# A change to a kernel

A Trainium2 kernel in raw Bass. Each change is traced through the code before it is run; then its result is given, and at the end why.

## The inputs

From the reference program:

~~~python
kernel_name = 'mk_gnn_resnorm_d2_gnn_r8_6b7390'
~~~

The reference program's inputs, by name, type and shape:

~~~text
x: float32 [1250, 512]
src: int32 [21250]
dst: int32 [21250]
edge_weight: float32 [21250]
node_vec1: float32 [1250, 1]
L0_gnn_f_w1: float32 [64, 16]
L0_gnn_f_b1: float32 [16]
L0_gnn_f_w2: float32 [16, 16]
L0_gnn_f_b2: float32 [16]
L0_gnn_s1_w: float32 [4, 16, 512]
L0_gnn_s1_b: float32 [4, 512]
L0_gnn_b1_w: float32 [4, 16, 512]
L0_gnn_b1_b: float32 [4, 512]
L0_gnn_wq: float32 [4, 512, 512]
L0_gnn_bq: float32 [4, 512]
L0_gnn_wk: float32 [4, 512, 512]
L0_gnn_bk: float32 [4, 512]
L0_gnn_wv: float32 [4, 512, 512]
L0_gnn_bv: float32 [4, 512]
L0_gnn_wo: float32 [4, 512, 512]
L0_gnn_bo: float32 [4, 512]
L0_gnn_s2_w: float32 [4, 16, 512]
L0_gnn_s2_b: float32 [4, 512]
L0_gnn_b2_w: float32 [4, 16, 512]
L0_gnn_b2_b: float32 [4, 512]
L0_gnn_m_w1: float32 [4, 512, 512]
L0_gnn_m_b1: float32 [4, 512]
L0_gnn_m_w2: float32 [4, 512, 512]
L0_gnn_m_b2: float32 [4, 512]
L1_gnn_weight: float32 [512, 512]
~~~

## The kernel

This version passes the check below. Parts that the changes do not touch are left out, as marked.

~~~python
from contextlib import ExitStack
import concourse.bass as bass
from concourse import mybir
ALU = mybir.AluOpType
ACT = mybir.ActivationFunctionType
AX = mybir.AxisListType
F32 = mybir.dt.float32
F32R = mybir.dt.float32r
BF16 = mybir.dt.bfloat16
F16 = mybir.dt.float16
I32 = mybir.dt.int32
P = 128
N = 1250
NT = -(-N // P)
NP = NT * P
LAST = N - (NT - 1) * P
D = 512
KT = D // P
H = 4
DH = D // H
LAYERS = 4
C16 = 16
# ... lines 23 to 27 left out
GK = 3
GE = GK * P
NG = -(-E // GE)
WIN = 28
SLOT = 128
CHUNK_G = 4
# ... lines 34 to 36 left out
UNROLL_G = 2 * CHUNK_G
# ... lines 38 to 42 left out
SLOTS = 6
STACK = SLOTS * C16 + 4
MB2_AT = 5
AHEAD_PIECES = KT + 2
S1, S2, B1, B2, BV, BO, MB2 = range(7)
KINDS, CKINDS = 7, 4
BIAS_ROWS = 3 * LAYERS * KT
BIG = 3.0e38
COND_PART = (0, 0, 0, 1, 1, 2)
WEIGHT_PART = (0, 1, 2, 0, 1, 0)
# ... lines 53 to 65 stand in the diff
TURN = (6.28125, 2029.0 / 2 ** 20, TWO_PI - 6.28125 - 2029.0 / 2 ** 20)
MAGIC = 1.5 * 2 ** 23
PI_IN = 3.1415925
# ... lines 69 to 79 left out
QKO = KT
MLP1 = QKO + 3 * H
MLP2 = MLP1 + KT
# ... lines 83 to 88 left out
PER = dict(
# ... lines 90 to 99 left out
    piece_hi=4 * H + 2 * KT, piece_split=4 * H + 2 * KT, pads_zero=3,
    bias_cur=1,
)
def build(nc, T, out):
    ctx = ExitStack()
    with ctx:
        def sb(name, shape, dt, c=ctx):
            return c.enter_context(nc.sbuf_tensor(name, shape, dt))
        def sem(name):
            return ctx.enter_context(nc.semaphore(name))
        w_dram = nc.dram_tensor("w_table", [NT, P, N], F32).ap()
        l_dram = nc.dram_tensor("l_table", [NT, P, N], F32).ap()
        w_stack = nc.dram_tensor("w_stack", [SLOTS, C16, CKINDS, LAYERS, D], BF16).ap()
        b_stack = nc.dram_tensor("b_stack", [3, KINDS, LAYERS, D], BF16).ap()
        ident = sb("ident", [P, P], F32)
        cstack = sb("cstack", [STACK, NP], BF16)
        stacks = sb("stacks_sb", [STACK, KINDS - 1, D], BF16)
# ... lines 117 to 124 left out
        drop = sb("drop", [P, 1], F32)
        nmax = sb("nmax", [P, 4], F32)
# ... lines 127 to 152 stand in the diff
            x0 = sb("x0", [P, NT, D], F32, fin)
        with ExitStack() as tables:
            CW = sb("CW", [P, 2, NT, N], F32, tables)
# ... lines 156 to 176 left out
        with ExitStack() as prep:
            rest_of_weights = sb("rest_of_weights", [P, V_HEAD], F32, prep)
            with ExitStack() as load:
                iota_i = sb("iota_i", [P, NP], I32, load)
# ... lines 181 to 197 left out
        with ExitStack() as fin:
            z_hi = sb("z_hi", [P, NT, D], F32R, fin)
            z_lo = sb("z_lo", [P, NT, D], F32R, fin)
        v_hi = sb("v_hi", [P, NT, D], F32R)
# ... lines 202 to 207 stand in the diff
                wpart = sb("wpart", [P, 3, NG, GK], BF16, prep)
        with ExitStack() as prep:
            row_part += [sb(f"row_part{i}", [KINDS + CKINDS * C16, LAYERS * D], BF16, prep) for i in (1, 2)]
            bias_rows = sb("bias_rows", [BIAS_ROWS, P], F32, prep)
# ... lines 212 to 218 left out
        with ExitStack() as prep:
# ... lines 220 to 222 left out
            iota_h = sb("iota_h", [P, NP], F16, prep)
# ... lines 224 to 228 left out
        prob = sb("prob", [P, 3, NP], F32)
        ps = ctx.enter_context(nc.psum_tensor("ps", [P, 8 * 512], F32))
        def bank(b, lo=0, hi=512):
            return ps[:, b * 512 + lo:b * 512 + hi]
        S = {name: sem(name) for name in PER}
        piece_in = [sem(f"piece_in{i}") for i in range(2)]
# ... lines 235 to 246 stand in the diff
        a_dist, a_onehot = sem("a_dist"), sem("a_onehot")
        e_win, e_parts, e_onehot, e_sum, e_count, e_chain = (sem(n) for n in ("e_win", "e_parts", "e_onehot", "e_sum", "e_count", "e_chain"))
        g_chain, g_onehot, g_sum = (sem(n) for n in ("g_chain", "g_onehot", "g_sum"))
# ... lines 250 to 256 stand in the diff
        fvar, x0_bn = sem("fvar"), sem("x0_bn")
        pool_passed, dve_passed, act_passed = sem("pool_passed"), sem("dve_passed"), sem("act_passed")
        z_ready, z_hi_done, z_split, pad_zero = (sem(n) for n in ("z_ready", "z_hi_done", "z_split", "pad_zero"))
# ... lines 260 to 266 stand in the diff
            return 7 if name in LATE_VALUES else (4, 7)[JOBS.index(name) % 2]
        def qk_bank(h, c):
# ... lines 269 to 271 left out
        def nt(t):
            return slice(t * P, (t + 1) * P)
        def y_tile(t):
# ... lines 275 to 281 stand in the diff
                return (PT[:, 8:10, :].rearrange("p d (j c) -> p j d c", j=2),
                        b.rearrange("p (j d c) -> p j d c", j=2, d=2))
            j, d = ROUNDS[r][0]
            return PT[:, d:d + 4, j * P:(j + 1) * P], b.rearrange("p (d c) -> p d c", d=4)
        def pieces(h, g, r):
# ... lines 287 to 290 left out
            if r == 3 and g == 0:
                return [QKO + 3 * h + 2]
# ... lines 293 to 298 stand in the diff
                return raw, wv_hi[:, n, :], wv_lo[:, n, :]
            if n >= MLP1:
                which, t = divmod(n - MLP1, KT)
                return raw, mw_hi[which][:, t, :], mw_lo[which][:, t, :]
            what = (n - QKO) % 3
            if what == 2:
                return raw, wo_hi[:], wo_lo[:]
            return raw.rearrange("p (t n) -> p t n", t=KT), wqk_hi[:, what], wqk_lo[:, what]
        def store(sp, j):
            n = P if j < NT - 1 else LAST
            sp.wait_ge(res_ready, j + 1)
            sp.dma_start(out[j * P:j * P + n, :], res[0:n, j % 2, :]).then_inc(stored[j % 2], 16)
# ... lines 311 to 318 stand in the diff
                sp.dma_start(dst[0:FULL_G, :], src[0:rows].rearrange("(g e) -> g e", e=GE)).then_inc(loaded, 16)
# ... lines 320 to 328 stand in the diff
            for k, name in enumerate(("s1_w", "s2_w", "b1_w", "b2_w")):
                rows = slice(KINDS + k * C16, KINDS + (k + 1) * C16)
                sp.dma_start(row_raw[rows, :].rearrange("j (l d) -> j l d", l=LAYERS),
                             T["L0_gnn_" + name].rearrange("l j d -> j l d")).then_inc(rows_in, 16)
# ... lines 333 to 340 stand in the diff
            sp.wait_ge(row_parts, 3)
            for i, part in enumerate(WEIGHT_PART):
                for k in range(CKINDS):
                    sp.dma_start(w_stack[i, :, k].rearrange("j l d -> j (l d)"),
                                 row_part[part][KINDS + k * C16:KINDS + (k + 1) * C16, :]).then_inc(stack_out, 16)
            for part in range(3):
                sp.dma_start(b_stack[part].rearrange("k l d -> k (l d)"), row_part[part][0:KINDS, :]).then_inc(stack_out, 16)
            def load_stacks(l, w, b, loaded):
                sp.dma_start(stacks[0:SLOTS * C16, w, :],
                             w_stack[:, :, w, bass.ds(l, 1), :].rearrange("i j k o d -> (i j) k (o d)")).then_inc(loaded, 16)
                sp.dma_start(stacks[SLOTS * C16:SLOTS * C16 + 3, b, :],
                             b_stack[:, b, bass.ds(l, 1), :].rearrange("i k o d -> i k (o d)")).then_inc(loaded, 16)
            def start_rows(l):
# ... lines 354 to 385 stand in the diff
            sp.wait_ge(tables_done, 1)
            for i in range(3):
# ... lines 388 to 400 stand in the diff
            def layer(l, ahead):
                sp.wait_ge(S["m2_ready"], START + l * NT)
                load_stacks(l, slice(S2, CKINDS, 2), slice(S2, CKINDS, 2), stacks2_in)
                sp.dma_start(stacks[SLOTS * C16:SLOTS * C16 + 3, MB2_AT:MB2_AT + 1, :],
                             b_stack[:, MB2:KINDS, bass.ds(l, 1), :].rearrange("i k o d -> i k (o d)")).then_inc(stacks2_in, 16)
# ... lines 406 to 438 left out
        def _(pool):
            pool.memset(src_i[:], -1).then_inc(pre_set, 1)
            pool.memset(nil[:], 0.0).then_inc(iota_set, 1)
            pool.memset(ident[:], 0.0).then_inc(iota_set, 1)
            pool.iota(iota_i[:], [[1, NP]], base=0, channel_multiplier=0).then_inc(iota_set, 1)
# ... lines 444 to 461 stand in the diff
            def link(m):
# ... lines 463 to 501 stand in the diff
                pool.tensor_copy(cparts[:, :, 3, :], c32[:, 1]).then_inc(cond_parts, 1)
                link(pool.tensor_copy(cparts[:, :, 4, :], c32[:, 1]))
                pool.wait_ge(cond_parts, 1)
                link(pool.tensor_tensor(c32[:, 1], c32[:, 1], cparts[:, :, 3, :], ALU.subtract))
                pool.tensor_copy(cparts[:, :, 5, :], c32[:, 1]).then_inc(cond_parts, 1)
# ... lines 507 to 516 stand in the diff
                with pool.If(flag < 1):
                    pool.wait_ge(e_win, c + 1)
# ... lines 519 to 528 left out
            def layer(l, ahead):
# ... lines 530 to 540 left out
                def rest(n, after=0):
                    wait("piece_hi", after * PER["piece_hi"] + n + 1)
                    raw, hi, lo = piece_parts(n)
                    pool.tensor_tensor(lo, raw, hi.bitcast(F32), ALU.subtract).then_inc(S["piece_split"], 1)
# ... lines 545 to 553 left out
                    wait("h_relu", 0)
                    settled()
# ... lines 556 to 561 stand in the diff
                settled()
                for b in range(3):
                    pool.memset(prob[:, b, N:NP], 0.0).then_inc(S["pads_zero"], 1)
# ... lines 565 to 598 left out
            for n in range(2 * NT):
                i = n % 4
                pool.wait_ge(fstats, n + 1)
                pool.tensor_scalar(rs[:, i:i + 1], mv[:, i, 1:2], EPS, None, ALU.add).then_inc(fvar, 1)
                pool.wait_ge(fvar, n + 1)
                pool.tensor_tensor(rs[:, i:i + 1], rs[:, i:i + 1], half[:], ALU.pow).then_inc(frstd, 1)
# ... lines 605 to 612 stand in the diff
            def biases():
                act.wait_ge(bias_turned, 1)
                act.activation(bias_all[:].rearrange("p k l t -> p (k l t)"), bank(7, 0, BIAS_ROWS), ACT.Copy)\
                   .then_inc(bias_copied, 1)
            def row_hi(i):
                if i == 0:
                    act.wait_ge(rows_in, 16 * (KINDS + CKINDS))
                else:
                    act.wait_ge(rchain, i)
# ... lines 622 to 629 stand in the diff
            def silu(i):
                lo, hi = NCHUNKS[i]
                act.wait_ge(hraw, i + 1)
                act.activation(hcond[:, lo:hi], ps[0:C16, (6 + i % 2) * 512:(6 + i % 2) * 512 + hi - lo], ACT.Silu, bias=f_b1[:, 0:1])\
                   .then_inc(hsilu, 1)
            def cond_copy():
                act.wait_ge(cond_raw, 1)
                raw = bank(7, 0, NT * C16).rearrange("p (t c) -> p t c", c=C16)
                act.activation(c32[:, 0], raw, ACT.Copy).then_inc(cond_hi, 1)
                act.activation(cparts[:, :, 0:3, :], raw.unsqueeze(2).to_broadcast([P, NT, 3, C16]), ACT.Copy).then_inc(cond_hi, 1)
            def cond_stack():
                act.wait_ge(cond_turned, 1)
# ... lines 642 to 651 stand in the diff
                for work in between.get(n, ()):
                    work()
                if n % UNROLL_G == DVE_GROUP:
# ... lines 655 to 670 left out
            def log_counts(n):
                t = L_ORDER[n]
                act.activation(CW[:, 0, t, :], CW[:, 0, t, :], ACT.Ln, bias=tiny[:]).then_inc(mask_ln, 1)
                act.wait_ge(mask_ln, 2 * n + 1)
                if n >= 2:
                    act.wait_ge(mask_done, n - 1)
                act.activation(lneg[:, n % 2, :], CW[:, 0, t, :], ACT.Relu, bias=drop[:], scale=ABSENT / 40).then_inc(mask_ln, 1)
            def layer(l, ahead):
                def wait(name, n):
                    act.wait_ge(S[name], START + l * PER[name] + n)
                def y_hi_(n, after=0):
                    t = n % NT
                    wait("y_turned", after * PER["y_turned"] + n + 1)
                    if l == 0 and n < NT and not after:
                        weights_stored(t)
                    act.activation(y_tile(t)[0], bank(5 + n % 2).rearrange("p (k c) -> p k c", k=KT),
                                   ACT.Copy).then_inc(S["y_hi"], 1)
# ... lines 688 to 694 stand in the diff
                        at += hi - lo
                    m.then_inc(S["qk_hi"], 1)
# ... lines 697 to 736 left out
                def piece_hi(n, after=0):
# ... lines 738 to 746 left out
                    raw, hi, _ = piece_parts(n)
# ... lines 748 to 753 left out
                wait("m2_ready", 0)
                wait("bias_cur", 1)
# ... lines 756 to 761 stand in the diff
                        for n in ACT_L_AT.get(t, ()):
                            log_counts(n)
# ... lines 764 to 831 left out
            for j in range(NT):
                for r, (lo, hi) in enumerate(WT_ROUNDS):
# ... lines 834 to 837 left out
                    act.activation(WT_hi[:, j % 2, lo:hi, :], bank(5 + n % 2, 0, (hi - lo) * P).rearrange("p (k c) -> p k c", c=P),
                                   ACT.Copy).then_inc(wt_hi_done, 1)
        @block.vector
# ... lines 841 to 857 stand in the diff
            dve.tensor_copy(ef[:, 2, :], dst_i[:]).then_inc(dst_cast, 1)
            dve.wait_ge(dst_cast, 1)
            link(dve.tensor_reduce(gcol[:, 0:1], ef[:, 2, :], AX.X, ALU.min))
            link(dve.tensor_scalar(gcol[:, 0:1], gcol[:, 0:1], float(N - WIN), None, ALU.min))
            dve.tensor_scalar(ef[:, 1, :], ef[:, 2, :], gcol[:, 0:1], None, ALU.subtract).then_inc(off_made, 1)
            dve.wait_ge(off_made, 1)
            dve.tensor_reduce(gcol[:, 1:2], ef[:, 1, :], AX.X, ALU.max).then_inc(off_made, 1)
            cols = GK * NG
# ... lines 866 to 880 left out
            link(dve.tensor_copy(parts[2], wres[:]))
            turned(2, 3).then_inc(eplan, 1)
            link(dve.tensor_reduce(viol[:], grow[:, 1, :], AX.X, ALU.max))
# ... lines 884 to 889 stand in the diff
                                  iota_h[:, 0:WIN].unsqueeze(1).unsqueeze(1).to_broadcast([P, CHUNK_G, GK, WIN]),
# ... lines 891 to 896 left out
            flag = dve.value_load(grow_i[0:1, NG:NG + 1], min_val=0, max_val=1)
            with dve.If(flag < 1):
                window(0, slice(0, CHUNK_G))
                for j in range(AHEAD):
                    for b in range(GK if j == DVE_GROUP else GK - 1):
# ... lines 902 to 909 stand in the diff
                dve.bn_aggr(mv[:, t, :], bn[:, t % 2, :]).then_inc(S["stats_ready"], 1)
            def groups(i):
                for j in range(UNROLL_G):
                    dve.wait_ge(e_sum, START + i * UNROLL_G + j + 1)
                    base = dve.value_load(grow_i[0:1, bass.ds(i * UNROLL_G + j, 1)], min_val=0, max_val=N - WIN)
                    sums = ps[:, (j % 2) * 3 * 512:(j % 2) * 3 * 512 + NT * SLOT].rearrange("p (t s) -> p t s", s=SLOT)
                    sums = sums[:, :, 0:4 * WIN].rearrange("p t (k w) -> p k t w", k=4)
                    counts = CW[:, 0, :, bass.ds(base, WIN)]
                    weights = CW[:, 1, :, bass.ds(base, WIN)]
                    at = START + i * 3 * UNROLL_G + 3 * j
                    ahead = bass.ds(i * UNROLL_G + j + AHEAD, 1)
                    dve.wait_ge(e_chain, at)
                    dve.tensor_tensor(weights, weights, sums[:, 1], ALU.add).then_inc(e_chain, 1)
                    dve.wait_ge(e_count, START + i * UNROLL_G + j)
                    dve.tensor_tensor(counts, counts, sums[:, 0], ALU.add).then_inc(e_count, 1)
                    dve.wait_ge(e_chain, at + 1)
                    dve.tensor_tensor(weights, weights, sums[:, 2], ALU.add).then_inc(e_chain, 1)
                    sources(j + AHEAD, 0, ahead)
                    dve.wait_ge(e_chain, at + 2)
                    dve.tensor_tensor(weights, weights, sums[:, 3], ALU.add).then_inc(e_chain, 1)
                    sources(j + AHEAD, 1, ahead)
                    if (j + AHEAD) % UNROLL_G == DVE_GROUP:
                        sources(j + AHEAD, 2, ahead)
                    if j == 0:
# ... lines 934 to 948 stand in the diff
                with dve.Fori(0, NT) as s:
                    with dve.Fori(0, NG) as g:
                        for b in range(GK):
                            step = s * NG * GK + g * GK + b
                            dve.wait_ge(g_chain, START + 3 * step)
# ... lines 954 to 963 left out
                            for k in range(2):
                                dst = CW[:, k, bass.ds(s, 1), :].rearrange("p o n -> p (o n)")
# ... lines 966 to 968 left out
            def log_table(n):
                t = L_ORDER[n]
                dve.wait_ge(mask_ln, 2 * n + 2)
                dve.scalar_tensor_tensor(out=CW[:, 0, t, :], in0=CW[:, 0, t, :], scalar=1.0 / SCALE, in1=lneg[:, n % 2, :],
                                         op0=ALU.mult, op1=ALU.subtract).then_inc(mask_done, 1)
# ... lines 974 to 1002 left out
            def layer(l, ahead):
# ... lines 1004 to 1018 left out
                def qk_lo_(h, c):
                    wait("qk_hi", GROUPS * h + c + 1)
                    b, at = qk_bank(h, c), 0
                    for i, first_col, end in QK_PARTS[c]:
                        cols = slice(first_col, end)
# ... lines 1024 to 1049 left out
                def pt_lo_(h, g, r):
# ... lines 1051 to 1053 left out
                    lo, _ = round_view(PT_lo, n, r)
# ... lines 1055 to 1077 left out
                for t in range(2, NT):
# ... lines 1079 to 1081 left out
                        center(t + 2)
                    y_lo_(t)
# ... lines 1084 to 1090 stand in the diff
                    elif t == 3:
                        stats(NT - 1)
# ... lines 1093 to 1176 left out
            def first(l, step):
# ... lines 1178 to 1181 left out
                else:
                    center(step)
                    y_lo_(step - 2)
                    norm(step)
# ... lines 1186 to 1193 stand in the diff
            def flink(m):
                fn[0] += 1
# ... lines 1196 to 1260 left out
        def _(pe):
            def mm(o, a, b, start, stop):
                return pe.matmul(o, a, b, start=start, stop=stop)
# ... lines 1264 to 1268 left out
            cols = GK * NG
# ... lines 1270 to 1282 left out
            pe.wait_ge(off_made, 2)
            for i in range(2):
# ... lines 1285 to 1303 stand in the diff
                    m = mm(o, f_one[:], f_b2[:], False, True)
                m.then_inc(cond_raw, 1)
            def turn_cond():
                pe.wait_ge(cond_parts, 2)
                for t in range(NT):
# ... lines 1309 to 1315 stand in the diff
                for work in between.get(n, ()):
                    work()
                with pe.If(flag < 1):
# ... lines 1319 to 1334 left out
            with pe.Else():
                with pe.Fori(0, NT) as s:
                    with pe.Fori(0, NG) as g:
                        for b in range(GK):
                            step = s * NG * GK + g * GK + b
# ... lines 1340 to 1382 left out
            def layer(l, ahead):
# ... lines 1384 to 1415 left out
                def values(t):
                    wait("y_split", t + 1)
                    job_bank_free(f"v{t}")
                    if t == 0:
                        wait("piece_split", QKO)
                    o = bank(job_bank(f"v{t}"))
                    mm(o, cstack[:, nt(t)], stacks[:, BV, :], True, False)
                    for k in range(KT):
                        m = mm3(o, yT[:, t, 0, k, :], yT[:, t, 1, k, :], wv_hi[:, k, :], wv_lo[:, k, :], False, k == KT - 1)
                    m.then_inc(S["v_ready"], 1)
# ... lines 1426 to 1466 left out
                def project(h, g, j):
# ... lines 1468 to 1475 left out
                    cols = slice(j * P, (j + 1) * P)
# ... lines 1477 to 1669 left out
def kernel(**inputs):
# ... lines 1671 to 1676 left out
    T = {name: nc.dram_tensor(f"in_{name}_dram", a.shape, _mybir.dt.from_np(a.dtype), kind="ExternalInput").ap()
# ... lines 1678 to 1682 left out
~~~

## The check

Each version is built for the chip and then run in the instruction-level simulator with its race detector on. The run must end, and the outputs must be finite and agree with the reference within bounds. A version can fail by a data race, a semaphore race, a deadlock, NaN or inf, wrong values, a read of memory that it has not written, or a refusal by the build. The simulator fills memory that was never written with NaN and refuses most reads of bytes that still belong to an earlier tile.

## Change 1, to the kernel above

~~~diff
--- before.py
+++ after.py
@@ -53,13 +53,18 @@
 START = NT
 GAP = NT * N - 8 * NP
 V_HEAD = NT * N - NT * 2 * D
-ZERO_BY_DMA, ZERO_BY_POOL, ZERO_SOURCE = range(7), (7, 8), NT - 1
+ZERO_BY_DMA, ZERO_SOURCE = range(7), NT - 1
+ZERO_BY_POOL = ((1, 7), (1, 8), (0, 9))
+ZERO_BY_ACT = range(9)
 W_PARTS = ((0, 2), (8, 10), (2, 4), (4, 6), (6, 8))
 L_ORDER = (4, 5, 6, 7, 8, 0, 1, 2, 3, 9)
-L_FIRST = 5
-ACT_L_AT = {1: (2,), 2: (3,), 3: (4,), 4: (5, 6), 5: (7,), 6: (8,), 7: (9,)}
-DVE_L_AT = {2: (2, 3), 3: (4,), 4: (5,), 5: (6,), 6: (7,), 7: (8,), 8: (9,)}
-EARLY_STATS = 3
+L_STORE = (0, 0, 1, 1, 2, 3, 3, 3, 3, 3)
+L_STORES = (2, 2, 1, 5)
+QK_STORES = {0: (0,), 1: (1,), 4: (2,)}
+ACT_L_AT = {2: (3,), 3: (4,), 4: (5, 6), 5: (7,), 6: (8,), 7: (9,)}
+DVE_L_AT = {2: (3,), 3: (4,), 4: (5,), 5: (6,), 6: (7,), 7: (8,), 8: (9,)}
+EARLY_STATS = 5
+HALF = NP // 2
 DVE_GROUP = 0
 ACT_GROUPS = tuple(j for j in range(8) if j != DVE_GROUP)
 TWO_PI = 6.283185307179586
@@ -127,26 +132,26 @@
         rsum = sb("rsum", [P, 4], F32)
         rinv = sb("rinv", [P, 4], F32)
         rnorm = sb("rnorm", [P, 8], F32)
-        f_w1 = sb("f_w1", [64, C16], F32)
+        f_w1 = sb("f_w1", [P, C16], F32)
         f_w2 = sb("f_w2", [C16, C16], F32)
         f_b1 = sb("f_b1", [C16, 1], F32)
         f_b2 = sb("f_b2", [1, C16], F32)
         f_one = sb("f_one", [1, P], F32)
-        fcol = sb("fcol", [64, 3], F32)
-        fcol_i = sb("fcol_i", [64, 1], I32)
+        fcol = sb("fcol", [P, 3], F32)
+        fcol_i = sb("fcol_i", [P, 1], I32)
         with ExitStack() as prep:
             row_raw = sb("row_raw", [KINDS + CKINDS * C16, LAYERS * D], F32, prep)
             row_part = [sb("row_part0", [KINDS + CKINDS * C16, LAYERS * D], BF16, prep)]
         piece = sb("piece", [P, 2, D], F32)
         wqk_hi = sb("wqk_hi", [P, 2, KT, DH], F32R)
+        with ExitStack() as prep:
+            wqk_raw = sb("wqk_raw", [P, 2, KT, DH], F32, prep)
         wqk_lo = sb("wqk_lo", [P, 2, KT, DH], F32R)
         with ExitStack() as prep:
-            sin_a = sb("sin_a", [64, NP], F32, prep)
-            with ExitStack() as after_sines:
-                c32 = sb("c32", [P, 2, NT, C16], F32, after_sines)
-                cparts = sb("cparts", [P, NT, SLOTS, C16], BF16, after_sines)
-            sin_b = sb("sin_b", [64, NP], F32, prep)
-            sin_c = sb("sin_c", [64, NP], F32, prep)
+            sin_a = sb("sin_a", [P, HALF], F32, prep)
+            sin_b = sb("sin_b", [P, HALF], F32, prep)
+            c32 = sb("c32", [P, 2, NT, C16], F32, prep)
+            cparts = sb("cparts", [P, NT, SLOTS, C16], BF16, prep)
             hcond = sb("hcond", [C16, NP], F32, prep)
         x = sb("x", [P, NT, D], F32)
         with ExitStack() as fin:
@@ -202,6 +207,8 @@
         v_lo = sb("v_lo", [P, NT, D], F32R)
         with ExitStack() as start_of_layer:
             wv_hi = sb("wv_hi", [P, KT, D], F32R, start_of_layer)
+            with ExitStack() as prep:
+                wv_raw = sb("wv_raw", [P, KT, D], F32, prep)
             wv_lo = sb("wv_lo", [P, KT, D], F32R, start_of_layer)
             with ExitStack() as prep:
                 eT = sb("eT", [P, 4, GK, NG + UNROLL_G], F32, prep)
@@ -235,12 +242,12 @@
         stacks1_in, stacks2_in, bo_in = sem("stacks1_in"), sem("stacks2_in"), sem("bo_in")
         noise_in, f_in, bias_in, x_in, src_in, weight_in, dst_in = (
             sem(n) for n in ("noise_in", "f_in", "bias_in", "x_in", "src_in", "weight_in", "dst_in"))
-        pre_set, rows_in, rchain, row_parts, stack_out, stack_set = (
-            sem(n) for n in ("pre_set", "rows_in", "rchain", "row_parts", "stack_out", "stack_set"))
+        pre_set, rows_in, rchain, row_parts, stack_out, stack_set, ones_set = (
+            sem(n) for n in ("pre_set", "rows_in", "rchain", "row_parts", "stack_out", "stack_set", "ones_set"))
         pchain, dchain, f_set, sin_ready, emb_ready, hraw, hsilu = (
             sem(n) for n in ("pchain", "dchain", "f_set", "sin_ready", "emb_ready", "hraw", "hsilu"))
-        cond_raw, cond_hi, cond_parts, cond_turned, cstack_set, iota_set = (
-            sem(n) for n in ("cond_raw", "cond_hi", "cond_parts", "cond_turned", "cstack_set", "iota_set"))
+        cond_raw, cond_hi, cond_parts, cond_turned, cstack_set, iota_set, iota_cast = (
+            sem(n) for n in ("cond_raw", "cond_hi", "cond_parts", "cond_turned", "cstack_set", "iota_set", "iota_cast"))
         zero_source, zero_dma, zero_pool, zero_act = (sem(n) for n in ("zero_source", "zero_dma", "zero_pool", "zero_act"))
         src_cast, off_made, dst_cast, edges_turned, bias_turned, bias_copied, eplan = (
             sem(n) for n in ("src_cast", "off_made", "dst_cast", "edges_turned", "bias_turned", "bias_copied", "eplan"))
@@ -250,7 +257,7 @@
         tables_done, mask_ln, mask_done = (sem(n) for n in ("tables_done", "mask_ln", "mask_done"))
         w_stored = [sem(f"w_stored{i}") for i in range(len(W_PARTS))]
         x0_in = sem("x0_in")
-        l_stored1, l_stored2 = sem("l_stored1"), sem("l_stored2")
+        l_stored = [sem(f"l_stored{i}") for i in range(len(L_STORES))]
         l_in = [sem(f"l_in{i}") for i in range(LBUFS)]
         lw_in, lw_turned, lw_hi_done, lw_split = (sem(n) for n in ("lw_in", "lw_turned", "lw_hi_done", "lw_split"))
         fchain, fstats, frstd, x1_ready, x1_turned, x1_hi, x1_split = (sem(n) for n in ("fchain", "fstats", "frstd", "x1_ready", "x1_turned", "x1_hi", "x1_split"))
@@ -260,7 +267,7 @@
         wt_in = [sem(f"wt_in{i}") for i in range(3)]
         wt_turned, wt_hi_done, wt_split, agg_ready, agg_added, res_ready = (sem(n) for n in ("wt_turned", "wt_hi_done", "wt_split", "agg_ready", "agg_added", "res_ready"))
         stored = [sem(f"stored{i}") for i in range(2)]
-        counted = [*S.values(), e_sum, e_chain, e_count, g_chain, a_dist, a_onehot]
+        counted_groups = [e_sum, e_chain, e_count, g_chain, a_dist, a_onehot]
         def t_bank(n):
             return 5 + n % 2
         def job_bank(name):
@@ -275,7 +282,7 @@
             return yT[:, t, 0], yT[:, t, 1]
         def y_cols(k, lo, hi):
             return yT[:, lo // P:hi // P, 0, k, :], yT[:, lo // P:hi // P, 1, k, :]
-        NCHUNKS = ((0, 512), (512, 1024), (1024, NP))
+        NCHUNKS = ((0, 512), (512, HALF), (HALF, HALF + 512), (HALF + 512, NP))
         def round_view(PT, n, r):
             b = bank(5 + n % 2)
             if r == 2:
@@ -293,6 +300,8 @@
             if r == 1 and 0 < g < 3 and h < H - 1:
                 return [QKO + 3 * (h + 1) + g - 1]
             return []
+        def first_raw(n):
+            return wv_raw[:, n, :] if n < QKO else wqk_raw[:, n - QKO]
         def piece_parts(n):
             raw = piece[:, n % 2, :]
             if n < QKO:
@@ -311,8 +320,6 @@
         block = ctx.enter_context(nc.Block())
         @block.sync
         def _(sp):
-            for s in counted:
-                sp.sem_inc(s, START)
             sp.wait_ge(pre_set, 2)
             rows = FULL_G * GE
             for dst, src, loaded in ((src_i[:], T["src"], src_in), (dst_i[:], T["dst"], dst_in), (ef[:, 3, :], T["edge_weight"], weight_in)):
@@ -320,9 +327,21 @@
                 sp.dma_start(dst[FULL_G:NG, 0:TAIL_E], src[rows:E].rearrange("(o e) -> o e", o=1)).then_inc(loaded, 16)
             sp.dma_start(dst_i[FULL_G:NG, TAIL_E:GE],
                          T["dst"][E - (GE - TAIL_E):E].rearrange("(o e) -> o e", o=1)).then_inc(dst_in, 16)
+            for s in counted_groups:
+                sp.sem_inc(s, START)
             sp.wait_ge(zero_source, 1)
             for t in ZERO_BY_DMA:
                 sp.dma_start(CW[:, 1, t, :], CW[:, 1, ZERO_SOURCE, :]).then_inc(zero_dma, 16)
+            zeros = CW[:, 1, ZERO_SOURCE, :].bitcast(BF16)
+            sp.dma_start(stacks[0:SLOTS * C16, CKINDS:KINDS - 1, :],
+                         zeros[0:SLOTS * C16, 0:(KINDS - 1 - CKINDS) * D].rearrange("p (k d) -> p k d", d=D)).then_inc(zero_dma, 16)
+            sp.dma_start(stacks[SLOTS * C16:STACK, S2 + 1:KINDS - 1, :],
+                         zeros[SLOTS * C16:STACK, 0:(KINDS - 2 - S2) * D].rearrange("p (k d) -> p k d", d=D)).then_inc(zero_dma, 16)
+            sp.wait_ge(ones_set, 1)
+            sp.dma_start(stacks[SLOTS * C16:STACK, S1:S2 + 1, :],
+                         cstack[SLOTS * C16:STACK, 0:2 * D].rearrange("p (k d) -> p k d", d=D)).then_inc(stack_set, 16)
+            for s in S.values():
+                sp.sem_inc(s, START)
             for i, name in enumerate(("L0_gnn_bq", "L0_gnn_bk", "L0_gnn_m_b1")):
                 rows = slice(i * LAYERS * KT, (i + 1) * LAYERS * KT)
                 sp.dma_start(bias_rows[rows, :], T[name].rearrange("l (t p) -> (l t) p", p=P)).then_inc(bias_in, 16)
@@ -333,8 +352,10 @@
             for k, name in enumerate(("s1_b", "s2_b", "b1_b", "b2_b", "bv", "bo", "m_b2")):
                 sp.dma_start(row_raw[k:k + 1, :], T["L0_gnn_" + name].rearrange("(o l) d -> o (l d)", o=1)).then_inc(rows_in, 16)
             sp.wait_ge(f_set, 2)
-            sp.dma_start(sin_a[:, 0:N], T["node_vec1"].rearrange("n o -> o n").broadcast_to([64, N])).then_inc(noise_in, 16)
-            sp.dma_start(f_w1[:], T["L0_gnn_f_w1"]).then_inc(f_in, 16)
+            noise = T["node_vec1"].rearrange("n o -> o n")
+            for i, (lo, hi) in enumerate(((0, HALF), (HALF, N))):
+                sp.dma_start(sin_a[i * 64:(i + 1) * 64, 0:hi - lo], noise[:, lo:hi].broadcast_to([64, hi - lo])).then_inc(noise_in, 16)
+                sp.dma_start(f_w1[i * 64:(i + 1) * 64, :], T["L0_gnn_f_w1"]).then_inc(f_in, 16)
             sp.dma_start(f_b1[:], T["L0_gnn_f_b1"].rearrange("(c o) -> c o", o=1)).then_inc(f_in, 16)
             sp.dma_start(f_w2[:], T["L0_gnn_f_w2"]).then_inc(f_in, 16)
             sp.dma_start(f_b2[:], T["L0_gnn_f_b2"].rearrange("(o c) -> o c", o=1)).then_inc(f_in, 16)
@@ -354,32 +375,31 @@
                 load_stacks(l, slice(S1, CKINDS, 2), slice(S1, BV + 1, 2), stacks1_in)
             def load_bo(l):
                 sp.dma_start(bo_rows[:], T["L0_gnn_bo"][bass.ds(l, 1), :].broadcast_to([P, D])).then_inc(bo_in, 16)
-            def load_piece(l, n):
-                sp.wait_ge(S["piece_split"], START + l * PER["piece_split"] + n - 1)
-                dst = piece[:, n % 2, :]
+            def piece_rows(l, n):
                 if QKO <= n < MLP1:
                     h, what = divmod(n - QKO, 3)
                     if what < 2:
                         w = T[("L0_gnn_wq", "L0_gnn_wk")[what]]
-                        src = w[bass.ds(l, 1), :, h * DH:(h + 1) * DH].rearrange("o (t p) n -> p (o t) n", p=P)
-                        dst = dst.rearrange("p (t n) -> p t n", t=KT)
-                    else:
-                        src = T["L0_gnn_wo"][bass.ds(l, 1), h * DH:(h + 1) * DH, :].rearrange("o p n -> p (o n)")
-                else:
-                    name, t = ("L0_gnn_wv", n) if n < QKO else (("L0_gnn_m_w1", n - MLP1) if n < MLP2 else ("L0_gnn_m_w2", n - MLP2))
-                    src = T[name][bass.ds(l, 1), t * P:(t + 1) * P, :].rearrange("o p n -> p (o n)")
-                sp.dma_start(dst, src).then_inc(piece_in[n % 2], 16)
-            sp.wait_ge(stack_set, 4)
+                        return w[bass.ds(l, 1), :, h * DH:(h + 1) * DH].rearrange("o (t p) n -> p (o t) n", p=P)
+                    return T["L0_gnn_wo"][bass.ds(l, 1), h * DH:(h + 1) * DH, :].rearrange("o p n -> p (o n)")
+                name, t = ("L0_gnn_wv", n) if n < QKO else (("L0_gnn_m_w1", n - MLP1) if n < MLP2 else ("L0_gnn_m_w2", n - MLP2))
+                return T[name][bass.ds(l, 1), t * P:(t + 1) * P, :].rearrange("o p n -> p (o n)")
+            def load_piece(l, n):
+                sp.wait_ge(S["piece_split"], START + l * PER["piece_split"] + n - 1)
+                dst = piece[:, n % 2, :]
+                if QKO <= n < MLP1 and (n - QKO) % 3 < 2:
+                    dst = dst.rearrange("p (t n) -> p t n", t=KT)
+                sp.dma_start(dst, piece_rows(l, n)).then_inc(piece_in[n % 2], 16)
+            sp.wait_ge(zero_dma, 16 * (len(ZERO_BY_DMA) + 2))
+            sp.wait_ge(stack_set, 16)
             sp.wait_ge(stack_out, 16 * (SLOTS * CKINDS + 3))
             start_rows(0)
-            for n in range(4):
-                load_piece(0, n)
+            for n in range(AHEAD_PIECES):
+                sp.dma_start(first_raw(n), piece_rows(0, n)).then_inc(piece_in[n % 2], 16)
             sp.wait_ge(cond_turned, 1)
             sp.dma_start(x[:, 0:NT - 1, :], T["x"][0:(NT - 1) * P, :].rearrange("(t p) d -> p t d", p=P)).then_inc(x_in, 16)
             sp.wait_ge(f_set, 3)
             sp.dma_start(x[0:LAST, NT - 1, :], T["x"][(NT - 1) * P:N, :]).then_inc(x_in, 16)
-            for n in range(4, AHEAD_PIECES):
-                load_piece(0, n)
             def store_weights(i):
                 lo, hi = W_PARTS[i]
                 sp.dma_start(w_dram[lo:hi].rearrange("t p n -> p t n"), CW[:, 1, lo:hi, :]).then_inc(w_stored[i], 16)
@@ -388,13 +408,11 @@
                 store_weights(i)
             for n, t in enumerate(L_ORDER):
                 sp.wait_ge(mask_done, n + 1)
-                sp.dma_start(l_dram[t], CW[:, 0, t, :]).then_inc(l_stored1 if n < L_FIRST else l_stored2, 16)
-                if n == 1:
-                    store_weights(3)
-                if n == L_FIRST - 1:
-                    store_weights(4)
-            sp.wait_ge(l_stored1, 16 * L_FIRST)
-            sp.wait_ge(l_stored2, 16 * (NT - L_FIRST))
+                sp.dma_start(l_dram[t], CW[:, 0, t, :]).then_inc(l_stored[L_STORE[n]], 16)
+                if n in (1, 2):
+                    store_weights(n + 2)
+            for i, count in enumerate(L_STORES):
+                sp.wait_ge(l_stored[i], 16 * count)
             for i in range(LBUFS):
                 sp.dma_start(Lr[:, i, 0:N], l_dram[i]).then_inc(l_in[i], 16)
             load_bo(0)
@@ -444,18 +462,19 @@
             pool.wait_ge(iota_set, 2)
             pool.affine_select(out=ident[:], in_=ident[:], pattern=[[-1, P]], compare_op=ALU.not_equal,
                                fill=1.0, base=0, channel_multiplier=1).then_inc(iota_set, 1)
-            for t in ZERO_BY_POOL:
-                pool.memset(CW[:, 1, t, :], 0.0).then_inc(zero_pool, 1)
-            pool.iota(fcol_i[0:32, :], [[0, 1]], base=1, channel_multiplier=1).then_inc(iota_set, 1)
+            for half_, t in ZERO_BY_POOL:
+                pool.memset(CW[:, half_, t, :], 0.0).then_inc(zero_pool, 1)
             pool.wait_ge(zero_pool, len(ZERO_BY_POOL))
-            pool.wait_ge(iota_set, 5)
-            pool.iota(fcol_i[32:64, :], [[0, 1]], base=1, channel_multiplier=1).then_inc(iota_set, 1)
-            pool.wait_ge(iota_set, 6)
+            pool.memset(cstack[SLOTS * C16:STACK, :], 1.0).then_inc(ones_set, 1)
+            pool.wait_ge(ones_set, 1)
+            for i in range(4):
+                pool.iota(fcol_i[32 * i:32 * i + 32, :], [[0, 1]], base=1, channel_multiplier=1).then_inc(iota_set, 1)
+                pool.wait_ge(iota_set, 5 + i)
             pool.memset(half[:], -0.5).then_inc(iota_set, 1)
             pool.memset(tiny[:], 2.0 ** -60).then_inc(iota_set, 1)
             pool.memset(drop[:], ABSENT / 40).then_inc(iota_set, 1)
             pool.memset(f_one[:], 1.0).then_inc(iota_set, 1)
-            pool.memset(sin_a[:, N:NP], 0.0).then_inc(f_set, 1)
+            pool.memset(sin_a[:, N - HALF:HALF], 0.0).then_inc(f_set, 1)
             pool.wait_ge(iota_set, 4)
             pool.tensor_copy(ident_b[:], ident[:]).then_inc(iota_set, 1)
             link_n = [0]
@@ -463,39 +482,10 @@
                 link_n[0] += 1
                 m.then_inc(pchain, 1)
                 pool.wait_ge(pchain, link_n[0])
-            def scaled(out, in_, by, op=ALU.mult):
-                link(pool.tensor_scalar(out, in_, by, None, op))
-            def phase():
-                pool.wait_ge(noise_in, 16)
-                pool.wait_ge(f_set, 2)
-                scaled(fcol[:, 0:1], fcol_i[:], TWO_PI / 16.0)
-                scaled(sin_a[:], sin_a[:], fcol[:, 0:1])
-                scaled(sin_b[:], sin_a[:], 1.0 / TWO_PI)
-                scaled(sin_b[:], sin_b[:], fcol[:, 1:2], ALU.add)
-            def turns():
-                scaled(sin_b[:], sin_b[:], MAGIC, ALU.add)
-                scaled(sin_b[:], sin_b[:], -MAGIC, ALU.add)
-            def less(c):
-                scaled(sin_c[:], sin_b[:], -c)
-                link(pool.tensor_tensor(sin_a[:], sin_a[:], sin_c[:], ALU.add))
-            def bounded():
-                scaled(sin_a[:], sin_a[:], fcol[:, 2:3], ALU.add)
-                scaled(sin_a[:], sin_a[:], PI_IN, ALU.min)
-                pool.tensor_scalar(sin_a[:], sin_a[:], -PI_IN, None, ALU.max).then_inc(sin_ready, 1)
-            def constants():
-                pool.memset(stacks[0:SLOTS * C16, CKINDS:KINDS - 1, :], 0.0).then_inc(stack_set, 1)
-                pool.wait_ge(stack_set, 1)
-                pool.memset(cstack[SLOTS * C16:STACK, :], 1.0).then_inc(stack_set, 1)
-                pool.memset(stacks[SLOTS * C16:STACK, S1:S2 + 1, :], 1.0).then_inc(stack_set, 1)
-                pool.memset(stacks[SLOTS * C16:STACK, S2 + 1:KINDS - 1, :], 0.0).then_inc(stack_set, 1)
-                pool.wait_ge(stack_set, 4)
-            def row_rest(i):
-                pool.wait_ge(row_parts, i + 1)
-                pool.tensor_tensor(row_raw[:], row_raw[:], row_part[i][:], ALU.subtract).then_inc(rchain, 1)
             def first_rest(n):
                 pool.wait_ge(S["piece_hi"], START + n + 1)
-                raw, hi, lo = piece_parts(n)
-                pool.tensor_tensor(lo, raw, hi.bitcast(F32), ALU.subtract).then_inc(S["piece_split"], 1)
+                _, hi, lo = piece_parts(n)
+                pool.tensor_tensor(lo, first_raw(n), hi.bitcast(F32), ALU.subtract).then_inc(S["piece_split"], 1)
             def cond_rest():
                 pool.wait_ge(cond_hi, 2)
                 link(pool.tensor_tensor(c32[:, 1], c32[:, 0], cparts[:, :, 0, :], ALU.subtract))
@@ -507,10 +497,7 @@
             def last_x():
                 pool.wait_ge(cond_turned, 1)
                 pool.memset(x[:, NT - 1, :], 0.0).then_inc(f_set, 1)
-            between = {1: (constants, phase), 2: (lambda: row_rest(0), turns), 3: (lambda: less(TURN[0]),),
-                       4: (lambda: row_rest(1),), 5: (lambda: less(TURN[1]),), 6: (lambda: less(TURN[2]), bounded),
-                       7: (lambda: first_rest(0), lambda: first_rest(1)), 10: (cond_rest,),
-                       11: (lambda: first_rest(2), lambda: first_rest(3)), 12: (last_x, lambda: first_rest(4), lambda: first_rest(5))}
+            between = {6: (cond_rest,), 9: (last_x,)}
             pool.wait_ge(eplan, 2)
             flag = pool.value_load(grow_i[0:1, NG:NG + 1], min_val=0, max_val=1)
             for c in range(NCH):
@@ -556,6 +543,10 @@
                 pool.tensor_copy(bias[:], bias_all[:, :, bass.ds(l, 1), :].rearrange("p k o t -> p k (o t)")).then_inc(S["bias_cur"], 1)
                 for t in range(NT - 1 if l else 0, NT):
                     rsqrt(t)
+                    if l == 0 and t == EARLY_STATS - 1:
+                        pool.wait_ge(tables_done, 1)
+                        for n in range(AHEAD_PIECES):
+                            first_rest(n)
                 wait("y_turned", NT)
                 if l == 0:
                     pool.wait_ge(mask_done, NT)
@@ -605,8 +596,12 @@
         @block.scalar
         def _(act):
             act.wait_ge(iota_set, 1)
-            for t in range(NT):
+            for t in ZERO_BY_ACT:
                 act.activation(CW[:, 0, t, :], nil[:].to_broadcast([P, N]), ACT.Copy).then_inc(zero_act, 1)
+                if t == 0:
+                    act.wait_ge(iota_set, 3)
+                    act.activation(iota_h[:], iota_i[:], ACT.Copy).then_inc(iota_cast, 1)
+            act.wait_ge(iota_cast, 1)
             def distance(group, q):
                 act.activation(dist[:, q % 2, :], iota_h[:], ACT.Abs, bias=eT[:, 0, GK - 1, group:group + 1], scale=-1.0)\
                    .then_inc(a_dist, 1)
@@ -622,8 +617,8 @@
                 act.activation(row_part[i][:], row_raw[:], ACT.Copy).then_inc(row_parts, 1)
             def first_hi(n):
                 act.wait_ge(piece_in[n % 2], 16 * (n // 2 + 1))
-                raw, hi, _ = piece_parts(n)
-                act.activation(hi, raw, ACT.Copy).then_inc(S["piece_hi"], 1)
+                _, hi, _ = piece_parts(n)
+                act.activation(hi, first_raw(n), ACT.Copy).then_inc(S["piece_hi"], 1)
             def sines():
                 act.wait_ge(sin_ready, 1)
                 act.activation(sin_a[:], sin_a[:], ACT.Sin).then_inc(emb_ready, 1)
@@ -642,10 +637,9 @@
                 for b, lo, hi in ((6, 0, 8 * P), (7, 8 * P, NP)):
                     act.activation(cstack[0:SLOTS * C16, lo:hi], bank(b).bitcast(BF16)[0:SLOTS * C16, 0:hi - lo], ACT.Copy)\
                        .then_inc(cstack_set, 1)
-            between = {2: (biases,), 3: (lambda: row_hi(0),), 9: (lambda: row_hi(1),), 17: (lambda: row_hi(2),),
-                       24: (lambda: first_hi(0), lambda: first_hi(1)), 28: (sines,), 29: (lambda: silu(0), lambda: silu(1)),
-                       32: (lambda: silu(2),), 35: (cond_copy,), 41: (lambda: first_hi(2), lambda: first_hi(3)), 43: (cond_stack,),
-                       47: (lambda: first_hi(4), lambda: first_hi(5))}
+            between = {4: (biases,), 6: (lambda: row_hi(0),), 12: (sines,), 14: (lambda: silu(0), lambda: silu(1)), 17: (lambda: silu(2), lambda: silu(3)),
+                       20: (cond_copy,), 22: (lambda: row_hi(1),), 28: (lambda: row_hi(2),), 31: (cond_stack,),
+                       **{44 + 2 * n: (lambda n=n: first_hi(n),) for n in range(AHEAD_PIECES)}}
             act.wait_ge(eplan, 2)
             flag = act.value_load(grow_i[0:1, NG:NG + 1], min_val=0, max_val=1)
             for n in range(NG):
@@ -688,7 +682,8 @@
                 def qk_hi_(h, c):
                     wait("qk_ready", GROUPS * h + c + 1)
                     if l == 0 and h == 0:
-                        act.wait_ge(l_stored1, 16 * L_FIRST)
+                        for i in QK_STORES.get(c, ()):
+                            act.wait_ge(l_stored[i], 16 * L_STORES[i])
                     b, at = qk_bank(h, c), 0
                     for i, lo, hi in QK_PARTS[c]:
                         m = act.activation((q_hi, k_hi)[i][:, lo:hi], bank(b, at, at + hi - lo), ACT.Identity, bias=bias[:, i, h:h + 1])
@@ -756,6 +751,8 @@
                 for t in range(1, NT):
                     if t > 1:
                         y_hi_(t)
+                    elif l == 0:
+                        log_counts(2)
                     for name in JOBS_AT.get(t, ()):
                         job_hi(name)
                     if l == 0:
@@ -841,17 +838,17 @@
         def _(dve):
             dve.memset(ef[:, 3, :], 0.0).then_inc(pre_set, 1)
             dve.memset(CW[:, 1, ZERO_SOURCE, :], 0.0).then_inc(zero_source, 1)
-            dve.memset(fcol[0:32, 1:3], 0.0)
-            dve.memset(fcol[32:64, 1:2], 0.25)
-            dve.memset(fcol[32:64, 2:3], TWO_PI / 4).then_inc(f_set, 1)
+            for i in (0, 64):
+                dve.memset(fcol[i:i + 32, 1:3], 0.0)
+                dve.memset(fcol[i + 32:i + 64, 1:2], 0.25)
+                m = dve.memset(fcol[i + 32:i + 64, 2:3], TWO_PI / 4)
+            m.then_inc(f_set, 1)
             dve.memset(eT[:], -1.0).then_inc(dchain, 1)
             link_n = [1]
             def link(m):
                 link_n[0] += 1
                 m.then_inc(dchain, 1)
                 dve.wait_ge(dchain, link_n[0])
-            dve.wait_ge(iota_set, 3)
-            link(dve.tensor_copy(iota_h[:], iota_i[:]))
             dve.wait_ge(src_in, 32)
             dve.tensor_copy(ef[:, 0, :], src_i[:]).then_inc(src_cast, 1)
             dve.wait_ge(dst_in, 48)
@@ -884,6 +881,7 @@
             link(dve.tensor_copy(grow_i[:, 0:NG], grow[:, 0, :]))
             dve.tensor_scalar(grow_i[:, NG:NG + 1], viol[:], float(WIN), None, ALU.is_ge).then_inc(eplan, 1)
             dve.wait_ge(eplan, 2)
+            dve.wait_ge(iota_cast, 1)
             def window(c, first):
                 off = eT[:, 1, :, first].rearrange("p b g -> p g b")
                 dve.tensor_tensor(win[:, c, :, 0, :].rearrange("p (g b) w -> p g b w", b=GK),
@@ -902,8 +900,8 @@
                         sources(j, b, slice(j, j + 1))
             dve.wait_ge(zero_source, 1)
             dve.wait_ge(zero_pool, len(ZERO_BY_POOL))
-            dve.wait_ge(zero_act, NT)
-            dve.wait_ge(zero_dma, 16 * len(ZERO_BY_DMA))
+            dve.wait_ge(zero_act, len(ZERO_BY_ACT))
+            dve.wait_ge(zero_dma, 16 * (len(ZERO_BY_DMA) + 2))
             def first_stats(t):
                 dve.bn_stats(bn[:, t % 2, :], x[:, t, :]).then_inc(S["bn_done"], 1)
                 dve.wait_ge(S["bn_done"], START + t + 1)
@@ -934,15 +932,37 @@
                         window(1, bass.ds(i * UNROLL_G + CHUNK_G, CHUNK_G))
                     if j == CHUNK_G:
                         window(0, bass.ds(i * UNROLL_G + UNROLL_G, CHUNK_G))
+            def angles():
+                dve.wait_ge(noise_in, 32)
+                dve.wait_ge(f_set, 2)
+                dve.wait_ge(iota_set, 8)
+                link(dve.tensor_scalar(fcol[:, 0:1], fcol_i[:], TWO_PI / 16.0, None, ALU.mult))
+                link(dve.tensor_scalar(sin_a[:], sin_a[:], fcol[:, 0:1], None, ALU.mult))
+                link(dve.tensor_scalar(sin_b[:], sin_a[:], 1.0 / TWO_PI, None, ALU.mult))
+                link(dve.tensor_scalar(sin_b[:], sin_b[:], fcol[:, 1:2], None, ALU.add))
+                link(dve.tensor_scalar(sin_b[:], sin_b[:], MAGIC, None, ALU.add))
+                link(dve.tensor_scalar(sin_b[:], sin_b[:], -MAGIC, None, ALU.add))
+                for c in TURN:
+                    link(dve.scalar_tensor_tensor(out=sin_a[:], in0=sin_b[:], scalar=-c, in1=sin_a[:], op0=ALU.mult, op1=ALU.add))
+                link(dve.tensor_scalar(sin_a[:], sin_a[:], fcol[:, 2:3], PI_IN, ALU.add, ALU.min))
+                dve.tensor_scalar(sin_a[:], sin_a[:], -PI_IN, None, ALU.max).then_inc(sin_ready, 1)
+            def row_rest(i):
+                dve.wait_ge(row_parts, i + 1)
+                dve.tensor_tensor(row_raw[:], row_raw[:], row_part[i][:], ALU.subtract).then_inc(rchain, 1)
+            def early_stats():
+                dve.wait_ge(x_in, 32)
+                for t in range(EARLY_STATS):
+                    first_stats(t)
+            between = {1: (angles,), 2: (lambda: row_rest(0),), 3: (lambda: row_rest(1),), NG // UNROLL_G - 1: (early_stats,)}
+            for i in range(NG // UNROLL_G - 1):
+                for work in between.get(i, ()):
+                    work()
+                with dve.If(flag < 1):
+                    groups(i)
+            for work in between[NG // UNROLL_G - 1]:
+                work()
             with dve.If(flag < 1):
-                with dve.Fori(0, NG // UNROLL_G - 1) as i:
-                    groups(i)
-            dve.wait_ge(x_in, 32)
-            for t in range(EARLY_STATS):
-                first_stats(t)
-            with dve.If(flag < 1):
-                with dve.Fori(NG // UNROLL_G - 1, NG // UNROLL_G) as i:
-                    groups(i)
+                groups(NG // UNROLL_G - 1)
                 dve.wait_ge(e_chain, START + 3 * NG)
                 dve.wait_ge(e_count, START + NG)
             with dve.Else():
@@ -1084,7 +1104,7 @@
                     if t + 2 < NT:
                         norm(t + 2)
                     if l == 0:
-                        if t + 3 < NT:
+                        if EARLY_STATS <= t + 3 < NT:
                             stats(t + 3)
                         for n in DVE_L_AT.get(t, ()):
                             log_table(n)
@@ -1186,8 +1206,8 @@
             for step in range(4):
                 first(0, step)
                 if step in (1, 2):
-                    first_stats(EARLY_STATS + step - 1)
                     log_table(step - 1)
+            log_table(2)
             for l in range(LAYERS):
                 layer(l, l < LAYERS - 1)
             fn = [0]
@@ -1285,19 +1305,22 @@
                 at = 2 * 512 + cols + i * NG
                 m = pe.transpose(ps[0:1, at:at + NG], gcol[:, i:i + 1], ident[0:NG, 0:NG])
             m.then_inc(edges_turned, 1)
-            pe.wait_ge(bias_in, 48)
-            pe.transpose(bank(7, 0, BIAS_ROWS), bias_rows[:], ident[0:BIAS_ROWS, 0:BIAS_ROWS]).then_inc(bias_turned, 1)
+            def turn_biases():
+                pe.wait_ge(bias_in, 48)
+                pe.transpose(bank(7, 0, BIAS_ROWS), bias_rows[:], ident[0:BIAS_ROWS, 0:BIAS_ROWS]).then_inc(bias_turned, 1)
             def hidden_cond(i):
                 lo, hi = NCHUNKS[i]
                 if i == 0:
-                    pe.wait_ge(f_in, 16 * 4)
+                    pe.wait_ge(f_in, 16 * 5)
                     pe.wait_ge(emb_ready, 1)
                     pe.wait_ge(bias_copied, 1)
-                elif i == 2:
-                    pe.wait_ge(hsilu, 1)
-                mm(ps[0:C16, (6 + i % 2) * 512:(6 + i % 2) * 512 + hi - lo], f_w1[:], sin_a[:, lo:hi], True, True).then_inc(hraw, 1)
+                elif i >= 2:
+                    pe.wait_ge(hsilu, i - 1)
+                half_ = lo // HALF
+                rows, cols = slice(half_ * 64, half_ * 64 + 64), slice(lo - half_ * HALF, hi - half_ * HALF)
+                mm(ps[0:C16, (6 + i % 2) * 512:(6 + i % 2) * 512 + hi - lo], f_w1[rows, :], sin_a[rows, cols], True, True).then_inc(hraw, 1)
             def make_cond():
-                pe.wait_ge(hsilu, 3)
+                pe.wait_ge(hsilu, 4)
                 for t in range(NT):
                     o = bank(7, t * C16, (t + 1) * C16)
                     mm(o, hcond[:, nt(t)], f_w2[:], True, False)
@@ -1309,7 +1332,8 @@
                     o = bank(6 + t // 8).bitcast(BF16)[0:SLOTS * C16, (t % 8) * P:(t % 8 + 1) * P]
                     m = pe.transpose(o, cparts[:, t].rearrange("p s c -> p (s c)"), ident_b[:])
                 m.then_inc(cond_turned, 1)
-            between = {29: (lambda: hidden_cond(0), lambda: hidden_cond(1)), 31: (lambda: hidden_cond(2),), 34: (make_cond,), 42: (turn_cond,)}
+            between = {3: (turn_biases,), 12: (lambda: hidden_cond(0), lambda: hidden_cond(1)), 15: (lambda: hidden_cond(2), lambda: hidden_cond(3)), 18: (make_cond,),
+                       29: (turn_cond,)}
             pe.wait_ge(eplan, 2)
             flag = pe.value_load(grow_i[0:1, NG:NG + 1], min_val=0, max_val=1)
             for n in range(NG):
~~~

### Trace

1. Hunks in order.
 - Constants: zero split, `L_STORE`, `QK_STORES`, `EARLY_STATS = 5`, `HALF = 640`.
 - Buffers: `f_w1`, `fcol`, `fcol_i` on 128 partitions; `sin_a`/`sin_b` [128,640], `sin_c` gone; new `wqk_raw`, `wv_raw`.
 - Semaphores: `ones_set`, `iota_cast`, four `l_stored`; `counted_groups`.
 - SP: START increments moved; `stacks` filled by DMA; noise in halves; first six pieces go to the raw buffers.
 - Pool: sine and row work removed, `first_rest` moved into layer 0.
 - ACT: casts `iota_h`, new `between`, staged `l_stored` waits, `log_counts(2)` moved.
 - DVE: gets `angles`, `row_rest`, unrolled `groups`, `log_table(2)`.
 - PE: bias turn, four hidden chunks, new `between`.

2. Zero coverage. W half: DMA 0..6, Pool 7 and 8, DVE 9. Count half: ACT 0..8, Pool 9. All 20 tables are written. DVE waits `zero_pool` 3, `zero_act` 9 and `zero_dma` 16*9 (7 tables plus 2 stack fills). Counts agree.

3. Stack fills. `zeros` has 2500 bf16 columns; the reads take 1024 and 2048. Destinations are rows 0:96 kinds 4:6, rows 96:100 kinds 2:6, and rows 96:100 kinds 0:2 from ones. They are disjoint, and the ones come from `cstack[96:100]` after `ones_set`. SP waits `zero_dma` 144 and `stack_set` 16 before `start_rows(0)`. DVE overwrites the zero source only after 144. Closed.

4. Can a semaphore be counted before START is added? For `S`, `bn_done` follows `x_in` and `piece_hi` follows `piece_in`, both issued by SP after `sp.sem_inc(s, START)`. For `counted_groups`, ACT may add to `a_dist` after `eplan`, whose DMAs were issued before the SP increment. A wait for START+1 = 11 still needs the 10 from SP plus the first completion, since group lookahead is a few, not eleven. DVE waits `e_chain` at START before adding. No wait can be met without START.

5. Does shifted `iota_set` break a reader? Now 4 at `affine_select`, 5..8 at the four iotas, each waited. `angles` waits 8, exactly the last iota. PE reads `f_one` in `make_cond`; its chain is `hsilu`, `emb_ready`, `sin_ready`, then DVE's `f_set` 2, whose Pool memset is issued after `f_one`. Each Q7 core runs its own share in order (the Trainium skill, GPSIMD engine reference), so core 0 wrote `f_one` first. Waits in left-out lines cannot be checked.

6. `iota_h` now comes from ACT. Values to 1279 are exact in fp16. ACT waits `iota_set` 3; DVE waits `iota_cast` before `window`, and ACT waits it before `distance`. Writers that reuse `iota_i` space from `window` onward follow that wait too.

7. Sine work. `f_set` 2 is DVE's fcol plus Pool's columns 610:640. Then noise fills 0:640 on rows 0:64 and 0:610 on rows 64:128, so nothing stays unwritten. `noise_in` 32 and `f_in` 80 match 2 and 5 DMAs. The chunks are 512, 128, 512, 128 with `half_` 0,0,1,1, and both matmul operands use the same 64 partitions. Bank 6 is rewritten after `hsilu` 1, bank 7 after `hsilu` 2; `make_cond` takes bank 7 after 4. The reduction keeps its three TURN steps, each linked. Closed.

8. Raw buffers. `wv_raw` is freed just before `wv_lo` is allocated, so they share bytes, as do `wqk_raw` and `wqk_lo`. `first_rest` subtracts in place, element for element, after `piece_hi` shows that ACT has read raw. `wqk_raw` also lies where `row_part0` was (8 KiB into piece plus wqk_hi), and `wv_raw` seems to start at `bias_rows`, `wv_hi` at `row_part1/2`. SP loads after `row_parts` 3 and all of `stack_out`. Third `row_hi` needs `rchain` 2, so both DVE row reads are done; ACT's `biases` at n=4 waits `bias_turned`, so PE's read of `bias_rows` is done too. Ordered.

9. x over sines. x begins at `sin_a`. Its load waits `cond_turned`, after PE read `cparts`, itself after `c32`, `hcond` and the sines. Closed.

10. Deadlock across `between`. DVE angles before group 8; ACT sines n=12; PE hidden 12 and 15; silu ACT 14 and 17; PE make_cond 18; ACT copy 20; Pool chunk 6 (groups 24..27); PE turn 29; ACT stack 31. Rows: ACT 6, DVE before 16, ACT 22, DVE before 24, ACT 28. Each wait points to work at a lower or equal group, so no cycle is seen. `first_hi(5)` at 54 needs NG > 54: DVE's `NG // UNROLL_G` with waits to `START + NG` needs a multiple of 8, and the passing code has key 47, so NG is 48 or at least 56. E is left out; 48 would lose pieces 2..5. This stays open here.

11. `first_rest` late. Pool does rsqrt 0..4 from five early stats, then `tables_done`, then six rests. The DVE early stats do not need Pool pieces. PE's `piece_split` wait comes in the layer. `EARLY_STATS <= t + 3` begins at t=2 with stats(5), so there is neither gap nor double.

12. Logs. DVE `log_table(2)` waits `mask_ln` 6; ACT runs `log_counts(2)` as the first act of t=1, needing only `mask_done` 1 from step 1. y_lo_(1) at step 3 already needed ACT that far. W parts 3 and 4 go out after stores 1 and 2, earlier than before.

13. Staged stores. Counts 2,2,1,5 match `L_STORE`. c=0 waits tables 4,5; c=1 adds 6,7; c=4 adds 8. Whether q_lo for c=0 lies inside tables 4,5 depends on left-out allocations. With order q_hi, q_lo, k_hi, k_lo from float 5120 the last k_lo columns reach table 8 only in c=4, which fits the keys. Other orders could race; this stays open.

14. Unrolled groups. `i` is now an int; `bass.ds` with an int already occurs in `start_rows(0)`. The last If still precedes `dve.Else()`. Register use of the many `value_load` calls is not shown.

15. Nothing printed fails. The riskiest access is the early DMA into `wv_raw`/`wqk_raw`, closed by `sp.wait_ge(stack_out, 16 * (SLOTS * CKINDS + 3))` after `row_parts` 3. Remaining doubt is q/k placement (a race), NG and registers. A pass is forecast.

Verdict before the run: it passes the check (chance of passing: 75 in 100).

### Result

The version failed with a semaphore race.

~~~text
SemaphoreRace: Activation (I-1966) waits for semaphore $140 piece_in0 >= 16, which can be met by SP (I-173) (incremented it to 16) and also by SP (I-177) (incremented it to 48): on hardware the wait may pass after either.
~~~

## Trying a fix

The message concerns Activation's wait for `piece_in0 >= 16`: SP's I-173 brings the count to 16, I-177 to 48. The new loop issues all `AHEAD_PIECES = KT + 2 = 6` loads with no wait between them, so pieces 0, 2 and 4 share `piece_in[0]` in flight, and 1, 3 and 5 share `piece_in[1]`. `first_hi` still waits for `16 * (n // 2 + 1)`. Parts of later loads can fill that count before piece 0 has landed. The former `load_piece` waited on `piece_split`. Restoring that wait would stop SP before it loads x, while `first_rest` now follows `tables_done` and statistics need x. The wait must therefore cover all three loads of its semaphore, 48, for every `n`; this mends both parities and keeps the early loads.

~~~diff
--- before.py
+++ after.py
@@ -617,5 +617,5 @@
                 act.activation(row_part[i][:], row_raw[:], ACT.Copy).then_inc(row_parts, 1)
             def first_hi(n):
-                act.wait_ge(piece_in[n % 2], 16 * (n // 2 + 1))
+                act.wait_ge(piece_in[n % 2], 16 * (AHEAD_PIECES // 2))
                 _, hi, _ = piece_parts(n)
                 act.activation(hi, first_raw(n), ACT.Copy).then_inc(S["piece_hi"], 1)
~~~

Each semaphore receives exactly 48 from the six first loads, so the wait can end only when all three have landed. Piece 6 waits for five `piece_split` counts and piece 7 for six, after the matching casts, so no later increment can enter; the totals for later pieces stay unchanged. The loads need nothing from these casts, so no cycle appears. Remaining risks are the q/k placement against `l_stored`, the moved START increments and the unseen `NG`. Chance of passing: 77 in 100.

The patched version passed the check.

The run confirms that the shared count caused the reported race and that no other failure stands behind it in the check; the patched version was not run on a chip. The patch cures the fault and keeps all six early loads. It gives up some overlap: `first_hi(0)` now waits for pieces 2 and 4 as well, and `first_hi(1)` for pieces 3 and 5. The calls that load pieces 6 and 7 stand in left-out lines, so the claim that no later increment can enter takes them to go through the printed `load_piece`. "The wait must therefore cover all three loads" is too strong, since a semaphore for each piece would also do.

## Why change 1 failed

The Trainium skill's DMA page gives the rule: completion is not FIFO per issuing engine, and in-flight DMAs that share a semaphore can fill each other's count. ACT could therefore read stale bytes on a chip (not run). Before the change, `load_piece` issued piece 2 only after piece 0 was copied and split, so each semaphore had one load outstanding.

The trace in hindsight. Step 8 left the fault out. It examined the early loads for reused bytes and closed with "Ordered", which speaks only of those bytes; it never set the loads' increments against the wait in `first_hi`. Step 15 is the false one: "Nothing printed fails" does not hold. It named these DMAs as the riskiest access and closed them with the `stack_out` wait, which bounds when they are issued and says nothing about which one has landed.

Step 10's doubt about NG being 48 was also too wide. The earlier Pool table ran `first_rest(4)` and `first_rest(5)` at chunk 12. With four groups a chunk that already points beyond 48 groups, and the patched version passes with ACT key 54. Step 12 is also inexact: only part 4 of the weights moves earlier, from `n == L_FIRST - 1` to `n == 2`, while part 3 still goes out at `n == 1`.

To carry over. When a change issues DMAs ahead by dropping the wait between them, count how many can be in flight on each semaphore. Below the total of all of them, a target does not say which has landed, so wait for that total, give each in-flight DMA its own semaphore, or keep the later DMA ordered after the wait on the earlier one.
